# A change to a kernel

A Trainium2 kernel in Tile for eight cores. Each change is traced through the code before it is run; then its result is given, and at the end why.

## The inputs

From the reference program:

~~~python
kernel_name = 'mk_decoder_postln_d1_seqx_r4_b71158'
~~~

The reference program's inputs, by name, type and shape, before any split over the cores:

~~~text
x: bfloat16 [16, 256, 512]
ctx_2048: bfloat16 [16, 256, 512]
L0_attn_W_Q: bfloat16 [16, 512, 128]
L0_attn_W_K: bfloat16 [16, 512, 128]
L0_attn_W_V: bfloat16 [16, 512, 128]
L0_attn_W_O: bfloat16 [16, 128, 512]
L0_attn_b_Q: bfloat16 [16, 128]
L0_attn_b_K: bfloat16 [16, 128]
L0_attn_b_V: bfloat16 [16, 128]
L0_attn_b_O: bfloat16 [512]
L0_xattn_Wh: bfloat16 [4, 128, 128]
L0_xattn_wg_w: bfloat16 [512, 512]
L0_xattn_wo_w: bfloat16 [512, 512]
L0_xattn_gn_gamma: bfloat16 [512]
L0_xattn_gn_beta: bfloat16 [512]
L0_ffn_w1: bfloat16 [1408, 512]
L0_ffn_w2: bfloat16 [1408, 512]
L0_ffn_w3: bfloat16 [512, 1408]
~~~

## The kernel

This version passes the check below.

~~~python
import ml_dtypes
import numpy as np
import concourse.bass as bass
import concourse.tile as tile
from concourse import mybir
from concourse.libnrt import PhysicalAddress, get_dma_mask_from_physical, logical_to_physical_core_id
BF = mybir.dt.bfloat16
F32 = mybir.dt.float32
AF = mybir.ActivationFunctionType
OP = mybir.AluOpType
AX = mybir.AxisListType
ALL = [list(range(8))]
RANKS = ("core_a", "core_b", "hbm")
NH = 16
LAG = 3
RS = float(1.0 / np.sqrt(128.0))
def input_shard_spec():
    return {
        "x": (RANKS, None, None),
        "ctx_2048": (RANKS, None, None),
        "L0_ffn_w1": (RANKS, None),
        "L0_ffn_w2": (RANKS, None),
        "L0_ffn_w3": (RANKS, None),
    }
def _routes(arm):
    first = arm.logical - arm.logical % 8
    me = int(arm) % 128
    order = []
    for r in range(8):
        ph = logical_to_physical_core_id(first + r, arm.node_id_4, trn_type="TRN2")
        order.append((bin(get_dma_mask_from_physical(me, ph)).count("1"), r, ph))
    taken, res = 0, {}
    for _, r, ph in sorted(order):
        free = get_dma_mask_from_physical(me, ph) & ~taken
        eng = [e for e in range(16) if free >> e & 1][:2]
        m = sum(1 << e for e in eng)
        taken |= m
        pa = PhysicalAddress.from_phys(ph)
        res[r] = (pa.rid, pa.pnc, m)
    return arm.logical % 8, res
NARM = 256
def _die_routes(arm):
    first, r = arm.logical - arm.logical % 8, arm.logical % 8
    me = int(arm) % 128
    def pick(q, n, taken):
        ph = logical_to_physical_core_id(first + q, arm.node_id_4, trn_type="TRN2")
        free = get_dma_mask_from_physical(me, ph) & ~taken
        m = sum(1 << e for e in [e for e in range(16) if free >> e & 1][:n])
        pa = PhysicalAddress.from_phys(ph)
        return pa.rid, pa.pnc, m
    hop_a, taken = [pick(r ^ 4, 8, 0)], 0
    taken = hop_a[0][2]
    for q in range(4):
        hop_a.append(pick(r - r % 4 + q, 2, taken))
        taken |= hop_a[-1][2]
    hop_b, taken = [], 0
    for q in range(4):
        if q != r % 4:
            hop_b.append(pick(r - r % 4 + q, 4, taken))
            taken |= hop_b[-1][2]
    return r, hop_a, hop_b
I32 = mybir.dt.int32
NEWTON_S = 2.0 ** (-4.0 / 9.0)
NEWTON_K = float(0x5F3759DF) - (4.0 / 9.0) * 2 ** 23
def _route0(arm):
    ph = logical_to_physical_core_id(arm.logical - arm.logical % 8, arm.node_id_4, trn_type="TRN2")
    m = get_dma_mask_from_physical(int(arm) % 128, ph)
    m = sum(1 << e for e in [e for e in range(16) if m >> e & 1][:8])
    pa = PhysicalAddress.from_phys(ph)
    return pa.rid, pa.pnc, m
def _send(tc, cc, items):
    for arm in tc.SwitchCoreId([mybir.EngineType.Pool], n=NARM):
        me, res = _routes(arm)
        for k, src, dst in items:
            cc.remote_dma_fused([
                bass.RemoteDMATransfer(dma_engine_mask=m, pieces=[
                    ([a], [bass.Dst(d, rid=rid, pnc=pnc, write_sem=cc.sems[k].sem)])
                    for a, d in zip(src(r), dst(me), strict=True)])
                for r, (rid, pnc, m) in res.items()])
def _decay():
    gam = (1.0 - 2.0 ** (-5.0 - np.arange(4, dtype=np.float32))).astype(np.float32)
    idx = np.arange(256, dtype=np.float32)
    expo = idx[None, :] - idx[:, None]
    with np.errstate(over="ignore"):
        d = np.where(expo[None] <= 0, gam[:, None, None] ** expo[None], 0.0).astype(np.float32)
    return d / np.sqrt(d.sum(axis=-1, dtype=np.float32))[:, None, :]
def _decay_tables():
    d = _decay() * np.float32(RS)
    dt = d.transpose(0, 2, 1)
    e1 = dt[:, 0:128, 0:128].transpose(1, 0, 2).reshape(128, 8, 64).transpose(1, 0, 2)
    e2 = np.stack([dt[:, 0:128, 128:256], dt[:, 128:256, 128:256]], 0)
    e2 = e2.reshape(8, 128, 128)
    return np.ascontiguousarray(np.concatenate([e1, e2], axis=2), dtype=np.float32)
def _signs():
    pm = np.zeros((128, 114), dtype=ml_dtypes.bfloat16)
    for c0, n in ((0, 64), (64, 48)):
        pm[0:n, c0:c0 + n] = np.eye(n)
        pm[n:2 * n, c0:c0 + n] = -np.eye(n)
        pm[0:2 * n, 112 + (n == 48)] = np.repeat([1.0, -1.0], n)
    return pm
def kernel(tc: tile.TileContext, ins: dict, outs: list) -> None:
    nc = tc.nc
    out = outs[0]
    x, ctx = ins["x"], ins["ctx_2048"]
    WQ, WK, WV, WO = (ins["L0_attn_W_" + c] for c in "QKVO")
    vec, act, pe, pool, sp = nc.vector, nc.scalar, nc.tensor, nc.gpsimd, nc.sync
    q_i, k_i = np.arange(128)[:, None], np.arange(128)[None, :]
    tri = np.where(k_i <= q_i, 0.0, 1e5).astype(np.float32)
    mask_t = nc.inline_tensor(np.concatenate([tri, np.zeros((128, 128), np.float32), tri], 1), name="mask_t")
    id_t = nc.inline_tensor(np.eye(128, dtype=ml_dtypes.bfloat16), name="id_t")
    pm_t = nc.inline_tensor(_signs(), name="pm_t")
    dec_t = nc.inline_tensor(_decay_tables(), name="dec_t")
    with (
        tc.sbuf_pool(name="per", bufs=1) as per,
        tc.sbuf_pool(name="st", bufs=4) as stp,
        tc.psum_pool(name="ps", bufs=1) as ps,
        tc.manual_schedule(engines={mybir.EngineType.PE, mybir.EngineType.SP}),
    ):
        def T(shape, dt, name):
            return per.tile(shape, dt, name=name)
        early_cm = tc.sbuf_pool(name="early", bufs=1)
        early = early_cm.__enter__()
        def E(shape, dt, name):
            return early.tile(shape, dt, name=name)
        def mm_ps(shape=(128, 512), dt=F32):
            return ps.tile(list(shape), dt, name="mm", tag="mm", bufs=2)
        def ch_ps(shape=(128, 512), dt=F32):
            return ps.tile(list(shape), dt, name="ch", tag="ch", bufs=2)
        def sc_ps(shape=(128, 512), dt=F32):
            return ps.tile(list(shape), dt, name="sc", tag="sc", bufs=2)
        def tr_ps(shape):
            return ps.tile(list(shape), BF, name="tr", tag="tr", bufs=1)
        f4n = [0]
        def f4():
            f4n[0] += 1
            return per.tile([128, 2112], BF, name="f4", bufs=3)
        warm = E([128, 512], BF, "warm")
        vec.memset(warm[:], 0.0)
        wp = sc_ps()
        for _ in range(10):
            pe.matmul(wp[:], warm[:, 0:128], warm[:], start=True, stop=True)
        pid = nc.partition_id()
        wq, wkk, wv, bvb = {}, {}, {}, {}
        def ldw(src, h0, n, tag, bufs):
            return early.tile([128, n, 4, 128], BF, name=tag, bufs=bufs), src, h0
        def go(a, lo, hi, eng=sp):
            t, src, h0 = a
            eng.dma_start(out=t[:, lo:hi], in_=src[h0 + lo:h0 + hi].rearrange("h (p k) e -> p h (k e)", k=4))
        xb = T([128, 4, 512], BF, "xb")
        def load_x(s, eng=sp):
            for b in range(2):
                eng.dma_start(out=xb[:, 2 * b + s, :], in_=x[b, s * 128:(s + 1) * 128, :])
        def load_v(ph, g):
            a = ldw(WV, 4 * g, 4, "wv", 2)
            wv[ph, g] = a[0]
            go(a, 0, 4)
            if ph == 0:
                sp.dma_start(out=bvb[:, g * 512:(g + 1) * 512],
                             in_=ins["L0_attn_b_V"][4 * g:4 * g + 4, :].rearrange("h e -> (h e)").unsqueeze(0).to_broadcast([128, 512]))
        bvb = T([128, 2048], BF, "bvb")
        ident = T([128, 128], BF, "ident")
        msk = T([128, 384], F32, "msk")
        def load_heads(ph, h, first=False):
            a, c = ldw(WQ, h, 2, "wq", 3), ldw(WK, h, 2, "wkk", 3)
            wq[ph, h // 2], wkk[ph, h // 2] = a[0], c[0]
            if first:
                go(a, 0, 1, act)
                go(c, 0, 1)
                go(a, 1, 2, act)
                go(c, 1, 2)
            else:
                go(a, 0, 2)
                go(c, 0, 2)
        sp.dma_start(out=xb[:, 0, :], in_=x[0, 0:128, :])
        act.dma_start(out=xb[:, 2, :], in_=x[1, 0:128, :])
        sp.dma_start(out=ident[:], in_=id_t[:, :])
        load_heads(0, 0, True)
        vecs = E([40, 128], BF, "vecs")
        for n, c in enumerate("QK"):
            pool.dma_start(out=vecs[n * 16:(n + 1) * 16, :], in_=ins["L0_attn_b_" + c][:, :])
        pool.dma_start(out=vecs[32:36, :], in_=ins["L0_xattn_gn_gamma"][:].rearrange("(h e) -> h e", h=4))
        pool.dma_start(out=vecs[36:40, :], in_=ins["L0_xattn_gn_beta"][:].rearrange("(h e) -> h e", h=4))
        sp.dma_start(out=msk[:], in_=mask_t[:, :])
        load_v(0, 0)
        load_heads(0, 2)
        load_heads(0, 4)
        load_v(0, 1)
        wo = T([128, NH, 512], BF, "wo")
        w1s, w3t = f4(), f4()
        w1a = w1s[:, 0:1024].rearrange("p (n d) -> p n d", n=2)
        w1b = w1s[0:96, 1024:2048].rearrange("p (n d) -> p n d", n=2)
        w3s = w3t[:, 0:1408]
        pm = E([128, 114], BF, "pm")
        mine8 = E([128, 3, 704], BF, "mine8")
        mine = [mine8[:, n, :] for n in range(3)]
        def load_ffn():
            for n, nm in enumerate(("L0_ffn_w1", "L0_ffn_w2")):
                sp.dma_start(out=w1a[:, n, :], in_=ins[nm][0:128, :])
                for k in range(2):
                    sp.dma_start(out=w1b[48 * k:48 * k + 48, n, :], in_=ins[nm][128:176, :])
            for k in range(2):
                sp.dma_start(out=w3s[64 * k:64 * k + 64, :], in_=ins["L0_ffn_w3"][:, :])
            sp.dma_start(out=pm[:], in_=pm_t[:, :])
        cb = {}
        whx = E([128, 4, 128], BF, "whx")
        bo = T([128, 512], BF, "bo")
        wg = T([128, 4, 512], BF, "wg")
        wox = T([128, 4, 512], BF, "wox")
        dec = T([128, 192], F32, "dec")
        def load_ctx(k):
            if k == 0:
                sp.dma_start(out=whx[:], in_=ins["L0_xattn_Wh"].rearrange("h d e -> d h e"))
            cb[k] = early.tile([128, 512], BF, name="cb", bufs=2)
            b, t = divmod(k, 2)
            sp.dma_start(out=cb[k][:], in_=ctx[b, t * 128:(t + 1) * 128, :])
        def load_wo(k):
            h = k * 4
            sp.dma_start(out=wo[:, h:h + 4, :], in_=WO[h:h + 4].rearrange("h e d -> e h d"))
        def load_rest():
            sp.dma_start(out=bo[:], in_=ins["L0_attn_b_O"][:].unsqueeze(0).to_broadcast([128, 512]))
            sp.dma_start(out=dec[:], in_=dec_t[bass.ds(pid, 1)].rearrange("o p f -> (o p) f"))
        def load_gate():
            sp.dma_start(out=wg[:], in_=ins["L0_xattn_wg_w"].rearrange("(h p) d -> p h d", p=128))
            sp.dma_start(out=wox[:], in_=ins["L0_xattn_wo_w"].rearrange("(h p) d -> p h d", p=128))
        nident = E([128, 128], BF, "nident")
        vec.tensor_scalar(nident[:], ident[:], -1.0, None, OP.mult)
        ones = T([128, 128], BF, "ones")
        vec.memset(ones[:], 1.0)
        onesf = T([128, 128], F32, "onesf")
        vec.memset(onesf[:], 1.0)
        xT = early.tile([128, 4, 2, 2, 128], BF, name="xT")
        def x_trans(s, bs=(0, 1)):
            for b in bs:
                tp = ch_ps((128, 4, 128), BF)
                for dk in range(4):
                    pe.transpose(tp[:, dk, :], xb[:, 2 * b + s, dk::4], ident[:])
                if s == 0 and b == 1:
                    act.copy(xT[:, :, s, b, :], tp[:])
                else:
                    vec.tensor_copy(xT[:, :, s, b, :], tp[:])
        x_trans(0)
        tp = tr_ps((128, 40))
        pe.transpose(tp[:], vecs[:], ident[0:40, 0:40])
        vT = T([128, 40], F32, "vT")
        vec.tensor_copy(vT[:], tp[:])
        nbq = T([128, 16], F32, "nbq")
        vec.tensor_scalar(nbq[:], vT[:, 0:16], -RS, None, OP.mult)
        qT, kT, vS, zT = {}, {}, {}, {}
        def qk_proj(s, h):
            qT[s, h] = per.tile([128, 2, 128], BF, name="qT", bufs=3)
            kT[s, h] = per.tile([128, 2, 128], BF, name="kT%d" % s, bufs=3 if s else NH)
            p = mm_ps((128, 2, 256))
            for n, w in enumerate((wq, wkk)):
                for dk in range(4):
                    pe.matmul(p[:, n, :], w[s, h // 2][:, h % 2, dk, :], xT[:, dk, s, :, :], start=dk == 0, stop=dk == 3)
            for n, (t, bias, scale) in enumerate(((qT[s, h], nbq[:, h:h + 1], -RS), (kT[s, h], vT[:, 16 + h:17 + h], 1.0))):
                d = t[:].rearrange("p b q -> p (b q)")
                if h % 2 == 0:
                    act.activation(d, p[:, n, :], AF.Identity, bias=bias, scale=scale)
                else:
                    vec.tensor_scalar(d, p[:, n, :], scale, bias, OP.mult, OP.add)
        def v_proj(s, g, b):
            if b == 0:
                vS[s, g] = per.tile([128, 2, 512], BF, name="vS%d" % s, bufs=2 if s else 4)
            p = mm_ps()
            for dk in range(4):
                pe.matmul(p[:], xT[:, dk, s, b, :], wv[s, g][:, :, dk, :], start=dk == 0, stop=dk == 3)
            vec.tensor_tensor(vS[s, g][:, b, :], p[:], bvb[:, g * 512:(g + 1) * 512], OP.add)
        live = {}
        def attn_scores(s, h):
            w = 128 * (s + 1)
            lo = 128 * s
            sc = sc_ps((128, 2, 256))
            sm = stp.tile([128, 2], F32, name="sm")
            nm = stp.tile([128, 2], F32, name="nm")
            rs = stp.tile([128, 2], F32, name="rs")
            ms = per.tile([128, 2, 256], F32, name="ms", bufs=2)
            e = per.tile([128, 2, 256], BF, name="e", bufs=4)
            for b in range(2):
                for c in range(s + 1):
                    pe.matmul(sc[:, b, c * 128:(c + 1) * 128], qT[s, h][:, b, :], kT[c, h][:, b, :], start=True, stop=True)
            for b in range(2):
                vec.tensor_tensor_reduce(ms[:, b, 0:w], sc[:, b, 0:w], msk[:, lo:lo + w], 1.0, 3.0e38,
                                         OP.add, OP.min, nm[:, b:b + 1])
                act.activation(e[:, b, 0:w], ms[:, b, 0:w], AF.Exp, bias=nm[:, b:b + 1], scale=-1.0,
                               accum_out=sm[:, b:b + 1])
            vec.reciprocal(rs[:], sm[:])
            for b in range(2):
                (pool if s == 0 and h < 8 else vec).tensor_scalar(e[:, b, 0:w], e[:, b, 0:w], rs[:, b:b + 1], None, OP.mult)
            live[s, h] = e
        last = [None]
        def attn_t(s, h):
            e = live.pop((s, h))
            n = s + 1
            tp = tr_ps((128, 2, 2, 128))
            for b in range(2):
                for c in range(n):
                    pe.transpose(tp[:, c, b, :], e[:, b, c * 128:(c + 1) * 128], ident[:])
            eT = per.tile([128, 2, 2, 128], BF, name="eT", bufs=2)
            last[0] = vec.tensor_copy(eT[:, 0:n], tp[:, 0:n]).ins
            live[s, h] = eT
        def attn_z(s, h):
            eT = live.pop((s, h))
            n = s + 1
            z = ps.tile([128, 2, 128], F32, name="z", tag="z", bufs=1)
            hs = slice((h % 4) * 128, (h % 4 + 1) * 128)
            for b in range(2):
                for c in range(n):
                    pe.matmul(z[:, b, :], vS[c, h // 4][:, b, hs], eT[:, c, b, :], start=c == 0, stop=c == s)
            if h == 0:
                zT[s] = per.tile([128, NH, 2, 128], BF, name="zT", bufs=1)
            act.copy(zT[s][:, h], z[:])
        gs = E([128, 8], F32, "gs")
        w1f, w2f = T([128, 4, 1408], BF, "w1f"), T([128, 4, 1408], BF, "w2f")
        w3q = T([128, 8, 11, 64], BF, "w3q")
        gall = E([128, 8, 8], F32, "gall")
        def gamma_abs(i):
            if i == 0:
                pool.memset(gs[:], 0.0)
            if i == 0 or i == 1:
                todo = ((128, w1a[:, i, :], i),)
            elif i == 2 or i == 3:
                todo = ((48, w1b[0:48, i - 2, :], 3 + i - 2),)
            else:
                k = i - 4
                todo = ((64, w3s[0:64, 512 * k:min(1408, 512 * k + 512)], (2, 5, 6)[k]),)
            for np_, w, col in todo:
                t = early.tile([128, 512], BF, name="qa", bufs=2)
                act.activation(t[0:np_, 0:w.shape[-1]], w, AF.Abs, accum_out=gs[0:np_, col:col + 1])
        def gamma_exchange():
            with tc.collective(replica_groups=ALL, shared_outs=[gall[:]], sems=1) as cc:
                inc = cc.remote_dma_broadcast_einops(gall[:], gs[:], remote_sem=cc.sems[0], repeat="R p f -> S p R f")
                cc.wait_inc(cc.sems[0], inc, acquire=[gall[:]])
        thr, nthr = E([128, 3], F32, "thr"), E([128, 3], F32, "nthr")
        qneg = {}
        qneg = {}
        sgn = E([128, 2], F32, "sgn")
        def qt_ps(dst, w, t):
            pe.matmul(dst, w, ident[:], start=True, stop=False)
            pe.matmul(dst, t, nident[:], start=False, stop=True)
        def quantize(k):
            if k == 0:
                p = tr_ps((128, 128)).bitcast(F32) if False else mm_ps((128, 64))
                pe.matmul(p[:], onesf[:], gall[:].rearrange("p r c -> p (r c)"), start=True, stop=True)
                tot = E([128, 8], F32, "tot")
                vec.tensor_reduce(tot[:], p[:].rearrange("p (r c) -> p c r", r=8), AX.X, OP.add)
                vec.tensor_tensor(thr[:, 2:3], tot[:, 2:3], tot[:, 5:6], OP.add)
                vec.tensor_tensor(thr[:, 2:3], thr[:, 2:3], tot[:, 6:7], OP.add)
                vec.tensor_tensor(thr[:, 0:2], tot[:, 0:2], tot[:, 3:5], OP.add)
                vec.tensor_scalar(thr[:], thr[:], 0.5 / (1408.0 * 512.0), 0.5e-8, OP.mult, OP.add)
                vec.tensor_scalar(nthr[:], thr[:], -1.0, None, OP.mult)
                vec.tensor_copy(sgn[:], pm[:, 112:114])
            elif k <= 2:
                n = k - 1
                t = early.tile([128, 512], BF, name="qn%d" % n, bufs=1)
                pool.tensor_scalar(t[:], w1a[:, n, :], nthr[:, n:n + 1], None, OP.is_lt)
                pool.tensor_scalar(w1a[:, n, :], w1a[:, n, :], thr[:, n:n + 1], None, OP.is_gt)
                pool.tensor_scalar(w1b[:, n, :], w1b[:, n, :], sgn[0:96, 1:2], thr[0:96, n:n + 1], OP.mult, OP.is_gt)
                qneg[n] = t
            elif k == 3:
                pool.tensor_scalar(w3s, w3s, sgn[:, 0:1], thr[:, 2:3], OP.mult, OP.is_gt)
            elif k <= 7:
                n, d0 = (k - 4) // 2, 2 * (k % 2)
                m3 = mine[n].rearrange("p (k c) -> p k c", k=4)
                tp = ch_ps((128, 2, 176))
                for dk in range(2):
                    ds = slice((d0 + dk) * 128, (d0 + dk + 1) * 128)
                    qt_ps(tp[:, dk, 0:128], w1a[:, n, ds], qneg[n][:, ds])
                    pe.matmul(tp[:, dk, 128:176], w1b[:, n, ds], pm[0:96, 64:112], start=True, stop=True)
                act.copy(m3[:, d0:d0 + 2, :], tp[:])
            elif k <= 9:
                lo, hi = (0, 6) if k == 8 else (6, 11)
                tp = ch_ps((128, 6, 64))
                for j in range(lo, hi):
                    pe.matmul(tp[:, j - lo, :], w3s[:, j * 128:(j + 1) * 128], pm[:, 0:64], start=True, stop=True)
                act.copy(mine[2].rearrange("p (j c) -> p j c", j=11)[:, lo:hi, :], tp[:, 0:hi - lo, :])
        qc = {}
        def quant_pieces(n, m):
            w = (w1f, w2f, w3q)[n]
            if n == 2:
                return [w[:, m].rearrange("p j c -> p (j c)")]
            return [w[:, dk, m * 176:(m + 1) * 176] for dk in range(4)]
        def quant_mine(n):
            return [mine[n]] if n == 2 else [mine[n][:, dk * 176:(dk + 1) * 176] for dk in range(4)]
        def quant_hop(h):
            if h == 0:
                qc["cm"] = tc.collective(replica_groups=ALL, shared_outs=[w1f[:], w2f[:], w3q[:]], sems=6)
                qc["cc"] = qc["cm"].__enter__()
            cc = qc["cc"]
            for arm in tc.SwitchCoreId([mybir.EngineType.Pool], n=NARM):
                me, hop_a, hop_b = _die_routes(arm)
                for n in range(3):
                    src = quant_mine(n) if h == 0 else quant_pieces(n, me ^ 4)
                    dst = quant_pieces(n, me if h == 0 else me ^ 4)
                    cc.remote_dma_fused([
                        bass.RemoteDMATransfer(dma_engine_mask=m, pieces=[
                            ([a], [bass.Dst(d, rid=rid, pnc=pnc, write_sem=cc.sems[3 * h + n].sem)])
                            for a, d in zip(src, dst, strict=True)])
                        for rid, pnc, m in (hop_b if h else hop_a)])
            for n, t in enumerate((w1f, w2f, w3q)):
                cc.wait_inc(cc.sems[3 * h + n], 12 if h else 16, acquire=[t[:]])
            if h == 1:
                qc["cm"].__exit__(None, None, None)
        cT = E([128, 4, 512], BF, "cT")
        gT = T([128, 4, 512], BF, "gT")
        vx = T([128, 2, 2, 4, 128], BF, "vx")
        whT = E([128, 4, 128], BF, "whT")
        mw = E([128, 4, 128], BF, "mw")
        def ctx_side(i):
            if i == -1:
                tp = ch_ps((128, 4, 128), BF)
                for h in range(4):
                    pe.transpose(tp[:, h, :], whx[:, h, :], ident[:])
                vec.tensor_copy(whT[:], tp[:])
            if i == 0:
                p = ch_ps((128, 4, 128))
                for h in range(4):
                    pe.matmul(p[:, h, :], whT[:, h, :], whT[:, h, :], start=True, stop=True)
                vec.tensor_copy(mw[:], p[:])
            if 1 <= i < 5:
                tt = i - 1
                tp = ch_ps((128, 4, 128), BF)
                for h in range(4):
                    pe.transpose(tp[:, h, :], cb[tt][:, h * 128:(h + 1) * 128], ident[:])
                vec.tensor_copy(cT[:, :, tt * 128:(tt + 1) * 128], tp[:])
            if 5 <= i < 9:
                h = i - 5
                p = ch_ps()
                pe.matmul(p[:], mw[:, h, :], cT[:, h, :], start=True, stop=True)
                act.copy(gT[:, h, :], p[:])
            if 9 <= i < 13:
                tt = i - 9
                p = ch_ps((128, 4, 128))
                for h in range(4):
                    pe.matmul(p[:, h, :], cT[:, h, tt * 128:(tt + 1) * 128], whx[:, h, :], start=True, stop=True)
                act.copy(vx[:, tt // 2, tt % 2], p[:])
        mhalf = T([128, 2], F32, "mhalf")
        vec.memset(mhalf[:], -0.5)
        def rstd_of(mv, eps, n, on_pool=False):
            if on_pool:
                ve = stp.tile([128, n], F32, name="ve")
                vec.tensor_scalar(ve[:], mv[:, :, 1], eps, None, OP.add)
                r = stp.tile([128, n], F32, name="rstd")
                pool.tensor_tensor(r[:], ve[:], mhalf[:, 0:n], OP.pow)
                return r
            ve = stp.tile([128, n], F32, name="ve")
            vec.tensor_scalar(ve[:], mv[:, :, 1], eps, None, OP.add)
            r = stp.tile([128, n], F32, name="rstd")
            vec.tensor_scalar(r[:].bitcast(I32), ve[:].bitcast(I32), -0.5, NEWTON_K, OP.mult, OP.add)
            sc = NEWTON_S
            for _ in range(2):
                t = stp.tile([128, n], F32, name="nt")
                if n == 1:
                    vec.scalar_tensor_tensor(t[:], r[:], ve[:], r[:], OP.mult, OP.mult)
                else:
                    vec.tensor_tensor(t[:], r[:], r[:], OP.mult)
                    vec.tensor_tensor(t[:], t[:], ve[:], OP.mult)
                vec.scalar_tensor_tensor(r[:], t[:], -3.0 * sc * sc, r[:], OP.add, OP.mult)
                sc = -2.0 * sc ** 3
            return r
        def ln_stats(mv, k, src):
            st6 = stp.tile([128, 6], F32, name="st6")
            vec.bn_stats(st6[:], src)
            vec.bn_aggr(mv[:, k, :], st6[:])
        def ln_apply(dst, src, mv, rstd, k, on_act):
            if on_act:
                nb = stp.tile([128, 1], F32, name="nb")
                vec.scalar_tensor_tensor(nb[:], mv[:, k, 0:1], -1.0, rstd[:, k:k + 1], OP.mult, OP.mult)
                act.activation(dst, src, AF.Identity, bias=nb[:], scale=rstd[:, k:k + 1])
            else:
                vec.tensor_scalar(dst, src, mv[:, k, 0:1], rstd[:, k:k + 1], OP.subtract, OP.mult)
        def layernorm(dst, src, eps=1e-5, on_act=False, on_pool=False):
            mv = stp.tile([128, 1, 2], F32, name="mv")
            ln_stats(mv, 0, src)
            ln_apply(dst, src, mv, rstd_of(mv, eps, 1, on_pool), 0, on_act)
        x1 = f4()[:, 0:2048].rearrange("p (s b d) -> p s b d", s=2, b=2)
        x1T = f4()[:, 0:2048].rearrange("p (k s b d) -> p k s b d", k=4, s=2, b=2)
        wT = f4()[:, 0:2048].rearrange("p (k s d) -> p k s d", k=4, s=2)
        x2 = T([128, 2, 2, 512], BF, "x2")
        x2T = x1T
        wTb = T([128, 4, 2, 256], BF, "wTb")
        id2 = T([128, 128], BF, "id2")
        vec.tensor_scalar(id2[:], ident[:], 2.0, None, OP.mult)
        fin = x1
        xr = xb
        def fold_bo():
            vec.tensor_tensor(xr[:], xb[:], bo[:].unsqueeze(1).to_broadcast([128, 4, 512]), OP.add)
        def transp(dst, src, on_act=True):
            tp = ch_ps((128, 4, 128), BF)
            for h in range(4):
                pe.transpose(tp[:, h, :], src[:, h * 128:(h + 1) * 128], ident[:])
            if on_act:
                act.copy(dst, tp[:])
            else:
                vec.tensor_copy(dst, tp[:])
        op = {}
        def oproj(s, b, lo=0, hi=NH):
            if lo == 0:
                op[s, b] = mm_ps()
                pe.matmul(op[s, b][:], ident[:], xr[:, 2 * b + s, :], start=True, stop=False)
            p = op[s, b]
            for h in range(lo, hi):
                pe.matmul(p[:], zT[s][:, h, b, :], wo[:, h, :], start=False, stop=h == NH - 1)
            if hi == NH:
                with tc.high_priority():
                    layernorm(x1[:, s, b, :], p[:], on_act=b == s, on_pool=s == 1)
        def x1_trans(s, b):
            transp(x1T[:, :, s, b, :], x1[:, s, b, :], on_act=b == 0)
        ex, aS, oS = {}, {}, {}
        def s_partial(s):
            nb = 1 + s
            w = 512 * nb
            sp_b = per.tile([128, 8, 128], BF, name="spb", bufs=1)
            rcv = per.tile([128, 8, 128], BF, name="rcv", bufs=1)
            flat = sp_b[:].rearrange("p r f -> p (r f)")
            for tb in range(nb):
                p = ch_ps((128, 4, 128))
                for h in range(4):
                    for b in range(2):
                        pe.matmul(p[:, h, :], gT[:, h, b * 256 + tb * 128:b * 256 + (tb + 1) * 128],
                                  x1T[:, h, s, b, :], start=b == 0, stop=b == 1)
                cp = vec.tensor_copy if tb else act.copy
                cp(flat[:, tb * 512:(tb + 1) * 512], p[:].rearrange("p h s -> p (h s)"))
            f = w // 8
            ex[s] = flat, rcv
        def s_send(s):
            f = 64 * (1 + s)
            flat, rcv = ex[s]
            rf = rcv[:].rearrange("p r f -> p (r f)")
            with tc.collective(replica_groups=ALL, shared_outs=[rcv[:]], sems=1) as cc:
                _send(tc, cc, [(0, lambda r: [flat[:, r * f:(r + 1) * f]], lambda m: [rf[:, m * f:(m + 1) * f]])])
                cc.wait_inc(cc.sems[0], 16, acquire=[rcv[:]])
        def s_reduce(s):
            f = 64 * (1 + s)
            rcv = ex[s][1][:].rearrange("p r f -> p (r f)")
            am = per.tile([128, 128], BF, name="am", bufs=1)
            aa = per.tile([128, 1024], BF, name="aa", bufs=1)
            sm = per.tile([128, 128], F32, name="ssum", bufs=1)
            p = ch_ps((128, 128))
            for r in range(8):
                pe.matmul(p[:, 0:f], ident[:], rcv[:, r * f:(r + 1) * f], start=r == 0, stop=r == 7)
            d = dec[:, 0:64] if s == 0 else dec[:, 64:192]
            vec.tensor_tensor(sm[:, 0:f], p[:, 0:f], d, OP.mult)
            sa = per.tile([128, 128], F32, name="sabs", bufs=1)
            vec.tensor_scalar(sa[:, 0:f], sm[:, 0:f], 1.0, None, OP.max)
            vec.scalar_tensor_tensor(am[:, 0:f], sm[:, 0:f], -1.0, sa[:, 0:f], OP.mult, OP.max)
            ex[s] = am, aa
        def s_gather(s):
            f = 64 * (1 + s)
            am, aa = ex[s]
            with tc.collective(replica_groups=ALL, shared_outs=[aa[:]], sems=1) as cc:
                _send(tc, cc, [(0, lambda r: [am[:, 0:f]], lambda m: [aa[:, m * f:(m + 1) * f]])])
                cc.wait_inc(cc.sems[0], 16, acquire=[aa[:]])
            aS[s] = aa[:]
        def w_gate(s, db):
            p = mm_ps((128, 2, 256))
            for d2 in range(2):
                for h in range(4):
                    pe.matmul(p[:, d2, :], wg[:, h, (db + d2) * 128:(db + d2 + 1) * 128],
                              x1T[:, h, s, :, :], start=h == 0, stop=h == 3)
            act.activation(wT[:, db:db + 2, s, :], p[:], AF.Relu)
            for h in range(db, db + 2):
                act.activation(wTb[:, h, s, :], wT[:, h, s, :], AF.Identity, scale=vT[:, 36 + h:37 + h])
                vec.tensor_scalar(wT[:, h, s, :], wT[:, h, s, :], vT[:, 32 + h:33 + h], None, OP.mult)
        def x_o(s):
            oh = [ch_ps((128, 2, 2, 128)) if s == 0 else sc_ps((128, 2, 2, 128)) for _ in range(2)]
            for h in range(4):
                for tb in range(2):
                    if s == 0:
                        lh = aS[0][:, h * 128:(h + 1) * 128] if tb == 0 else ones[:]
                    else:
                        lh = aS[1][:, tb * 512 + h * 128:tb * 512 + (h + 1) * 128]
                    pe.matmul(oh[h // 2][:, h % 2], lh, vx[:, :, tb, h, :], start=tb == 0, stop=tb == 1)
            oS[s] = oh
        yns, mvs = {}, {}
        def x_norm(s):
            oh = oS[s]
            mv = stp.tile([128, 2, 2], F32, name="mv2")
            for b in range(2):
                st12 = stp.tile([128, 2, 6], F32, name="st12")
                for hp in range(2):
                    vec.bn_stats(st12[:, hp, :], oh[hp][:, :, b, :])
                vec.bn_aggr(mv[:, b, :], st12[:].rearrange("p a b -> p (a b)"))
            rstd = rstd_of(mv, 1e-3, 2, s == 1)
            for b in (1, 0):
                yn = per.tile([128, 4, 128], BF, name="yn", bufs=2)
                for hp in range(2):
                    ln_apply(yn[:, 2 * hp:2 * hp + 2, :], oh[hp][:, :, b, :], mv, rstd, b, b == 1)
                yns[s, b] = yn
        gp = {}
        def x_gate(s, bs0=(0, 1)):
            if bs0[0] == 0:
                gp[s] = per.tile([128, 4, 2, 128], BF, name="pT", bufs=1)
            pT = gp[s]
            for b in bs0:
                yT = ch_ps((128, 4, 128), BF)
                for h in range(4):
                    pe.transpose(yT[:, h, :], yns[s, b][:, h, :], ident[:])
                yg = per.tile([128, 4, 128], BF, name="yg", bufs=2)
                bs = slice(b * 128, (b + 1) * 128)
                vec.tensor_tensor(yg[:], yT[:], wT[:, :, s, bs], OP.mult)
                vec.tensor_tensor(pT[:, :, b, :], yg[:], wTb[:, :, s, bs], OP.add)
        xo = {}
        def x_out(s, bs0=(0, 1)):
            pT = gp[s]
            if bs0[0] == 0:
                xo[s] = stp.tile([128, 2, 2], F32, name="mv2")
            mv = xo[s]
            pp = {}
            for b in bs0:
                p = pp[b] = ch_ps()
                pe.matmul(p[:], ident[:], x1[:, s, b, :], start=True, stop=False)
                for h in range(4):
                    pe.matmul(p[:], pT[:, h, b, :], wox[:, h, :], start=False, stop=h == 3)
                if s:
                    layernorm(x2[:, s, b, :], p[:], on_act=b == 1, on_pool=True)
                else:
                    ln_stats(mv, b, p[:])
            if s == 0:
                rstd = rstd_of(mv, 1e-5, 2)
                for b in (1, 0):
                    ln_apply(x2[:, s, b, :], pp[b][:], mv, rstd, b, b == 1)
        def x2_trans(s, bs0=(0, 1)):
            for b in bs0:
                transp(x2T[:, :, s, b, :], x2[:, s, b, :], on_act=b == 0)
        def wsl(w, dk, j):
            return w[:, dk, j * 128:(j + 1) * 128]
        hT, th = {}, []
        def hid(dst, p0, p1, shape):
            t = late.tile(shape, F32, name="th", bufs=3)
            tt = t[:] if len(shape) == 2 else t[:, 0:p0.shape[1]]
            act.activation(tt, p0, AF.Tanh, scale=0.5)
            last[0] = vec.scalar_tensor_tensor(dst, tt, 1.0, p1, OP.add, OP.mult).ins
        def ffn_a(j0, j1):
            for j in range(j0, j1):
                if j % 2 == 0:
                    hT[0, j // 2] = late.tile([128, 2, 256], BF, name="hA", bufs=6)
                p = sc_ps((128, 2, 256)) if j < 4 else mm_ps((128, 2, 256))
                for n, w in enumerate((w1f, w2f)):
                    for dk in range(4):
                        pe.matmul(p[:, n, :], wsl(w, dk, j), x2T[:, dk, 0, :, :], start=dk == 0, stop=dk == 3)
                hid(hT[0, j // 2][:, j % 2, :], p[:, 0, :], p[:, 1, :], [128, 256])
        def ffn_b(b, lo=0, hi=11):
            for j0 in range(lo, hi, 2):
                nj = min(2, 11 - j0)
                if j0 % 4 == 0:
                    hT[1 + b, j0 // 4] = late.tile([128, 4, 128], BF, name="hB", bufs=6)
                p = ch_ps((128, 2, 2, 128)) if b == 0 and j0 < 8 else mm_ps((128, 2, 2, 128))
                for jj in range(nj):
                    for n, w in enumerate((w1f, w2f)):
                        for dk in range(4):
                            pe.matmul(p[:, n, jj, :], wsl(w, dk, j0 + jj), x2T[:, dk, 1, b, :], start=dk == 0, stop=dk == 3)
                hid(hT[1 + b, j0 // 4][:, j0 % 4:j0 % 4 + nj, :], p[:, 0, 0:nj], p[:, 1, 0:nj], [128, 2, 128])
        fo = {}
        def ffn_out(s, b, lo=0, hi=11):
            if lo == 0:
                fo[s, b] = sc_ps() if s else mm_ps()
                pe.matmul(fo[s, b][:], id2[:], x2[:, s, b, :], start=True, stop=False)
            p = fo[s, b]
            for j in range(lo, hi):
                lh = hT[0, j // 2][:, j % 2, b * 128:(b + 1) * 128] if s == 0 else hT[1 + b, j // 4][:, j % 4, :]
                pe.matmul(p[:], lh, w3q[:, :, j, :], start=False, stop=j == 10)
            if hi == 11 and s == 1:
                ln3(s, b)
        def ln3(s, b):
            layernorm(fin[:, s, b, :], fo[s, b][:], 4e-5, on_pool=s == 1 and b == 1)
        def emit(cc, pieces):
            for arm in tc.SwitchCoreId([mybir.EngineType.Pool], n=NARM):
                me, res = _routes(arm)
                rid, pnc, m = _route0(arm)
                for s, b in pieces:
                    k = 2 * s + b
                    d = ev[k][me // 4][:, me % 4, :]
                    if me:
                        cc.remote_dma_fused([bass.RemoteDMATransfer(
                            dma_engine_mask=m, srcs=[fin[:, s, b, :]],
                            dsts=[bass.Dst(d, rid=rid, pnc=pnc, write_sem=cc.sems[k + (k == 3 and me > 3)].sem)])])
                    elif k == 3:
                        cc.wait_entry_barrier(synchronizes=[fin[:, s, b, :]])
                        cc.wait_inc(cc.sems[3], 3 * 8, acquire=[ev[k][0]])
                        cc.wait_inc(cc.sems[4], 4 * 8, acquire=[ev[k][1]])
                    else:
                        cc.wait_entry_barrier(synchronizes=[fin[:, s, b, :]])
                        cc.wait_inc(cc.sems[k], 7 * 8, acquire=[ev[k][0], ev[k][1]])
        def store(pieces):
            ov = out.rearrange("(r b) s d -> s r b d", b=2)
            with tc.If(pid == 0):
                for s, b in pieces:
                    k = 2 * s + b
                    sl = slice(s * 128, (s + 1) * 128)
                    sp.dma_start(out=ov[sl, 0, b, :], in_=fin[:, s, b, :])
                    sp.dma_start(out=ov[sl, 1:4, b, :], in_=ev[k][0][:, 1:4, :])
                    act.dma_start(out=ov[sl, 4:8, b, :], in_=ev[k][1])
        def hp(f, *a):
            with tc.high_priority():
                return f(*a)
        def step(g):
            if 0 <= g - LAG < 2 * NH:
                attn_t(*divmod(g - LAG, NH))
            if g < 2 * NH:
                qk_proj(*divmod(g, NH))
            if 0 <= g - 1 < 2 * NH:
                attn_scores(*divmod(g - 1, NH))
            q, r = divmod(g - 1, 4)
            if 0 <= q < 8 and r < 2:
                v_proj(q // 4, q % 4, r)
            if 0 <= g - LAG < 2 * NH:
                attn_z(*divmod(g - LAG, NH))
            if g % 2 == 0 and g // 2 + 3 < NH:
                k = g // 2 + 3
                load_heads(k // 8, 2 * (k % 8))
            if g % 4 == 3 and g // 4 + 2 < 8:
                k = g // 4 + 2
                load_v(k // 4, k % 4)
        def drain(g):
            attn_t(*divmod(g - LAG, NH))
            if g == 32:
                attn_scores(1, NH - 1)
                oproj(1, 0, 0, 13)
            if g == 33:
                oproj(1, 1, 0, 13)
            if g == 34:
                for b in range(2):
                    oproj(1, b, 13, 15)
            attn_z(*divmod(g - LAG, NH))
        loads = {0: load_ffn, 4: lambda: load_ctx(0), 5: lambda: load_ctx(1), 7: lambda: load_x(1),
                 8: lambda: load_wo(0),
                 9: lambda: load_wo(1), 11: lambda: load_wo(2), 12: lambda: load_wo(3), 13: load_rest,
                 16: load_gate}
        plan = {
            4: [(gamma_abs, 0)], 5: [(gamma_abs, 1)], 6: [(gamma_abs, 2)], 7: [(gamma_abs, 3)],
            8: [(gamma_abs, 4)], 9: [(gamma_abs, 5)], 10: [(gamma_abs, 6), (gamma_exchange,)],
            12: [(quantize, 0), (quantize, 1), (quantize, 2), (quantize, 3), (x_trans, 1, (0,))],
            13: [(x_trans, 1, (1,))], 14: [(quantize, 4)], 15: [(quantize, 5)],
            16: [(quantize, 6), (fold_bo,)], 17: [(quantize, 7)],
            18: [(oproj, 0, 0), (oproj, 0, 1)],
            19: [(x1_trans, 0, 0)], 20: [(x1_trans, 0, 1)],
            21: [(hp, s_partial, 0), (s_send, 0)],
            22: [(quantize, 8), (w_gate, 0, 0)], 23: [(quantize, 9), (w_gate, 0, 2)],
            24: [(hp, s_reduce, 0), (s_gather, 0)], 25: [(quant_hop, 0)],
            26: [(x_o, 0), (x_norm, 0)],
            28: [(quant_hop, 1)], 29: [(x_gate, 0, (0,))], 30: [(x_gate, 0, (1,))], 31: [(x_out, 0)],
        }
        for g in range(2 * NH):
            step(g)
            if g in loads:
                loads[g]()
            for f, *a in plan.get(g, ()):
                f(*a)
            if 7 <= g < 21:
                ctx_side(g - 8)
                if g in (9, 10):
                    load_ctx(g - 7)
        early_cm.__exit__(None, None, None)
        late_cm = tc.sbuf_pool(name="late", bufs=1, reuse_waits="tile")
        late = late_cm.__enter__()
        for g in range(2 * NH, 2 * NH + LAG):
            drain(g)
        hp(x2_trans, 0)
        oproj(1, 0, 15)
        ffn_a(0, 1)
        oproj(1, 1, 15)
        ffn_a(1, 3)
        hp(x1_trans, 1, 0)
        hp(x1_trans, 1, 1)
        ffn_a(3, 4)
        hp(s_partial, 1)
        s_send(1)
        w_gate(1, 0)
        w_gate(1, 2)
        ffn_a(4, 6)
        hp(s_reduce, 1)
        s_gather(1)
        ffn_a(6, 10)
        hp(x_o, 1)
        hp(x_norm, 1)
        ffn_a(10, 11)
        ffn_out(0, 0)
        hp(x_gate, 1, (0,))
        hp(x_gate, 1, (1,))
        ffn_out(0, 1, 0, 3)
        hp(x_out, 1, (0,))
        hp(x_out, 1, (1,))
        ffn_out(0, 1, 3)
        hp(x2_trans, 1, (0,))
        ev = {}
        for k in range(4):
            ev[k] = [late.tile([128, 4, 512], BF, name="ev%d%d" % (k, n))[:] for n in range(2)]
        with tc.collective(replica_groups=ALL, shared_outs=[a for k in range(4) for a in ev[k]], sems=5) as cc:
            ffn_b(0, 0, 2)
            hp(x2_trans, 1, (1,))
            ln3(0, 0)
            ln3(0, 1)
            ffn_b(0, 2)
            emit(cc, [(0, 0), (0, 1)])
            ffn_out(1, 0)
            ffn_b(1)
            emit(cc, [(1, 0)])
            ffn_out(1, 1)
            emit(cc, [(1, 1)])
        store([(0, 0), (0, 1), (1, 0), (1, 1)])
        late_cm.__exit__(None, None, None)
~~~

## The check

Each version is built for the chip and then run in the instruction-level simulator with its race detector on. The run must end, and the outputs must be finite and agree with the reference within bounds. A version can fail by a data race, a semaphore race, a deadlock, NaN or inf, wrong values, a read of memory that it has not written, or a refusal by the build. The simulator fills memory that was never written with NaN and refuses most reads of bytes that still belong to an earlier tile. Tile gives a tile its slot at its first write; tiles of one tag take their slots in the order in which the code first writes them, while other ready work may be reordered; a deadlock over slots is found when the kernel is built.

## Change 1, to the kernel above

~~~diff
--- before.py
+++ after.py
@@ -133,7 +133,7 @@
         f4n = [0]
         def f4():
             f4n[0] += 1
-            return per.tile([128, 2112], BF, name="f4", bufs=3)
+            return per.tile([128, 2112], BF, name="f4", bufs=4)
         warm = E([128, 512], BF, "warm")
         vec.memset(warm[:], 0.0)
         wp = sc_ps()
@@ -286,7 +286,7 @@
                                accum_out=sm[:, b:b + 1])
             vec.reciprocal(rs[:], sm[:])
             for b in range(2):
-                (pool if s == 0 and h < 8 else vec).tensor_scalar(e[:, b, 0:w], e[:, b, 0:w], rs[:, b:b + 1], None, OP.mult)
+                vec.tensor_scalar(e[:, b, 0:w], e[:, b, 0:w], rs[:, b:b + 1], None, OP.mult)
             live[s, h] = e
         last = [None]
         def attn_t(s, h):
@@ -731,10 +731,10 @@
             4: [(gamma_abs, 0)], 5: [(gamma_abs, 1)], 6: [(gamma_abs, 2)], 7: [(gamma_abs, 3)],
             8: [(gamma_abs, 4)], 9: [(gamma_abs, 5)], 10: [(gamma_abs, 6), (gamma_exchange,)],
             12: [(quantize, 0), (quantize, 1), (quantize, 2), (quantize, 3), (x_trans, 1, (0,))],
-            13: [(x_trans, 1, (1,))], 14: [(quantize, 4)], 15: [(quantize, 5)],
-            16: [(quantize, 6), (fold_bo,)], 17: [(quantize, 7)],
+            13: [(x_trans, 1, (1,))],
+            15: [(fold_bo,)], 16: [(quantize, 4)], 17: [(quantize, 5)],
             18: [(oproj, 0, 0), (oproj, 0, 1)],
-            19: [(x1_trans, 0, 0)], 20: [(x1_trans, 0, 1)],
+            19: [(x1_trans, 0, 0), (quantize, 6)], 20: [(x1_trans, 0, 1), (quantize, 7)],
             21: [(hp, s_partial, 0), (s_send, 0)],
             22: [(quantize, 8), (w_gate, 0, 0)], 23: [(quantize, 9), (w_gate, 0, 2)],
             24: [(hp, s_reduce, 0), (s_gather, 0)], 25: [(quant_hop, 0)],
~~~

### Trace

1. The diff, hunk by hunk.
 - `f4` goes from `bufs=3` to `bufs=4`: one more 2112 × 2 = 4224-byte SBUF slot per partition.
 - The scaling of `e` by `rs` runs on `vec` always; before, `pool` took it for s = 0 and h < 8.
 - In `plan`, quantize 4 and 5 move from trips 14, 15 to 16, 17; quantize 6 and 7 from 16, 17 to 19, 20; `fold_bo` from 16 to 15. These touch `w1a`, `w1b`, `qneg`, `mine8`, tag `ch`, `xb` and `bo`.

2. Slots of tag `f4`. There are five tiles, first written in this order: `w1s` and `w3t` in `load_ffn` (trip 0), `x1` in `oproj(0, b)` (trip 18), `x1T` in `x1_trans` (trip 19), `wT` in `w_gate(0, 0)` (trip 22). With four slots, w1s, w3t, x1 and x1T each take a fresh one. Only wT needs a release.

3. Does the late quantize 6 and 7 block x1T? The last reads of `w1s` are quantize 7's matmuls in trip 20, after x1_trans(0,0) in trip 19 on the manually ordered PE. Three slots would have made x1T wait for a read queued behind it; slot 3 removes that wait.

4. What does wT wait for? If it takes w1s's slot, the readers are gamma_abs (trips 4 to 7), quantize 1 and 2 (trip 12) and quantize 4 to 7 (16, 17, 19, 20). All PE reads precede the trip-22 matmuls. If it took w3t's slot instead, quantize 9 (trip 23) would be the last reader. Between the w_gate(0,0) matmuls and quantize 9, PE has qk_proj of trip 23, which uses the other `mm` slot, and `ch` work. So the wait has no ring either way.

5. Space, in bytes per partition. `per`: xb, bvb 8192; ident, msk 1792; f4 16896; wo 16384; bo, wg, wox, dec 9984; ones, onesf, vT, nbq 992; qT, kT 11264; vS 12288; ms, e, eT 10240; zT 8192; w1f, w2f, w3q 33792; gT, vx 8192; mhalf 32; x2, wTb, id2 8448; spb, rcv 4096; am, aa, ssum, sabs 3328; yn, pT, yg 6144. The sum is 160256. `late`: hA 6144, hB 6144, th 3072, eight `ev` 32768, together 48128. `early` is near 44.3 KB, so late is the peak. `st` has eleven small tags times four, 1536 with 32-byte padding. Total 209920.
 The Trainium skill's SBUF page gives about 208 KiB usable, 212992. About 3072 bytes remain, so it fits on this count.

6. The scaling on `vec`. Input and output are `e` (bf16 SBUF), and the scalar is fp32 `rs[:, b:b+1]`, a [P,1] operand that VectorE accepts. The same line already ran on vec for h ≥ 8 and s = 1. `rs` is written by `vec.reciprocal` just before; the VectorE page warns that a same-engine read after write needs a wait, and Tile tracks that dependency and generates its semaphores. Exact in-place overlap keeps each element on its own address. `attn_t` still depends on this write.

7. `fold_bo` in trip 15: does it overwrite `xb` before the transposes read it? `x_trans(1, (0,))` is in trip 12 and `(1,)` in trip 13; load_x(1) is in trip 7. `bo` is loaded by load_rest in trip 13. The first read of `xr` is oproj in trip 18. Every reader of plain x is traced earlier, so the in-place add is ordered after it.

8. Quantize inputs. `qneg[0]`, `qneg[1]` and thresholded `w1a`, `w1b` are made in trip 12. k = 4, 5 give n = 0, d0 = 0, 2; k = 6, 7 give n = 1, d0 = 0, 2. All columns of mine[0] and mine[1] are filled by trip 20, and mine[2] in 22 and 23, before quant_hop(0) reads them in trip 25. `qn0`, `qn1` have separate names, and `early` closes after trip 31.

9. Tag `ch`, two banks, trips 19 and 20: x1_trans, quantize 6 or 7, then ctx_side(11) or (12), preceded in trip 18 by ctx_side(10). Does any evacuation wait on later PE work? x1T has a free slot; `m3` lies in mine8 and `vx` is a single persistent tile. Each ch tile is copied out with inputs already produced. A quantize tile is 2 × 176 × 4 = 1408 bytes, inside one bank.

10. Collectives: trip 21 s_send, 24 s_gather, 25 and 28 hops keep order, counts and semaphores. Removing pool multiplies takes no wait away from them, since none of those sends reads `e`.

11. Weighing. The riskiest access is the x1T write in trip 19 while w1s is still to be read in trip 20; `bufs=4` closes it. The narrowest margin is space, about 3 KiB. No fault follows from the lines, so the forecast is that the version passes.

Verdict before the run: it passes the check (chance of passing: 88 in 100).

### Result

The version passed the check.

## Why change 1 passed

A near version deadlocked:

~~~text
concourse.bass_interp.DeadlockException: Deadlock detected!
Tile f4_212 (needed by I-1274, InstTensorCopy from kernel.py::493) is waiting for a slot of tag 'f4' (without tag= or offset=, a tile's tag is its name) of pool 'per' (bufs=3); all of that tag's slots are held by f4_162, f4_163, f4_211.
Tile wq_1332 (needed by I-1334, InstDMACopy from kernel.py::148) is waiting for a slot of tag 'wq' (without tag= or offset=, a tile's tag is its name) of pool 'early' (bufs=3); all of that tag's slots are held by wq_1023, wq_1145, wq_936.
[cut]
~~~

From that version to this one:

~~~diff
--- before.py
+++ after.py
@@ -134,5 +134,5 @@
         def f4():
             f4n[0] += 1
-            return per.tile([128, 2112], BF, name="f4", bufs=3)
+            return per.tile([128, 2112], BF, name="f4", bufs=4)
         warm = E([128, 512], BF, "warm")
         vec.memset(warm[:], 0.0)
~~~

The place most likely to break is the first write of `x1T`. Five tiles share tag `f4`, first written in the order `w1s`, `w3t`, `x1`, `x1T`, `wT`. `x1T` is written at trip 19 by `x1_trans(0, 0)`, but after this change quantize 6 and 7 still read `w1a` and `w1b`, both views of `w1s`, in trips 19 and 20. The code puts PE in `tc.manual_schedule`, so those reads stay behind the x1 transposes.

The line that keeps it right is `bufs=4`: `x1T` takes a fresh slot, and only `wT`, first written at trip 22, needs a release.

The near version differs only in `bufs=3`. Its message has `f4_212` waiting while `f4_162`, `f4_163` and `f4_211` hold all three slots; by the order of the `f4()` calls these are likely `x1T` and `w1s`, `w3t`, `x1`. The copy out of the transpose then cannot run, the `ch` banks are not emptied, and later PE work, with the quantize matmuls that would free `w1s`, stays behind it. The rule, from the message: a tile waits until one of its tag's slots is released. The `wq` line is likely a consequence: `load_heads` needs a slot that stalled projections still hold.

On a chip. No chip run of this version is shown, and a pass in the simulator leaves that open.

The trace in hindsight. The forecast was right. Step 3 decided it: it saw that quantize 7's reads of `w1s` lie behind `x1_trans(0, 0)` on PE and that the fourth slot removes the wait, and the near version's message bears this out. Step 4 correctly leaves `wT` free of a ring whichever slot it takes. Its words "and `ch` work" are false: between the `w_gate(0, 0)` matmuls and quantize 9 the code gives PE only `step(23)`, whose `attn_t`, `qk_proj`, `attn_scores` and `attn_z` use the tags `tr`, `mm`, `sc` and `z`; none of them needs `wT`, so the conclusion stands.

Step 5 holds in "`st` has eleven small tags times four": the names are sm, nm, rs, ve, rstd, nt, st6, nb, mv, mv2 and st12, which is eleven, and `st12` holds 2 × 6 × 4 = 48 bytes, so with 32-byte padding the pool takes 10 × 128 + 256 = 1536; the count and total stand. The pass settles the space doubt, since the build accepted the kernel.

To carry over. When reads of a tile are moved past the first write of a later tile of the same tag, on an engine kept in manual order, list the tag's tiles in first-write order and check that the later one has a free slot without those reads.
